# Cross-attention, self-attention and a top-two routed expert feed-forward layer

A Trainium2 kernel in raw Bass, and a series of changes to it. Each change is traced through the code, then its result is given.

The kernel handles 1024 tokens as eight tiles of 128 rows, with one instruction stream per engine in a single Block. It first attends over 1601 context rows: the PE transposes into a ring of three PSUM banks, ACT and the vector engine copy those out, and Pool builds the mask bound and adds the residual. It then runs self-attention and routing per tile, and Pool scatters every token to two expert slots in DRAM. Last it takes 23 slots of 128 rows through the expert weights with a Gelu, and Pool adds the weighted rows into `acc`. Semaphores order the engines, and the class `Steps` counts the increments that the vector engine and Pool each make and await on their own queue.

## The inputs

The reference program's inputs, by name, type and shape:

~~~text
x: float32 [16, 64, 512]
ctx_1024: float32 [16, 1601, 512]
mask_BxSxS2_ik1: int32 [16, 64, 1601]
L0_xattn_gamma: float32 [512]
L0_xattn_beta: float32 [512]
L0_attn_W_qkv: float32 [1536, 512]
L0_attn_W_out: float32 [512, 512]
L0_ffn_router_w: float32 [8, 512]
L0_ffn_expert_w1: float32 [8, 2048, 512]
L0_ffn_expert_w2: float32 [8, 512, 2048]
~~~

## The kernel

This version passes the check below. Parts that the changes do not touch are left out, as marked.

~~~python
from contextlib import ExitStack
import concourse.bass as bass
from concourse import mybir
ALU = mybir.AluOpType
ACT = mybir.ActivationFunctionType
AX = mybir.AxisListType
F32 = mybir.dt.float32
I32 = mybir.dt.int32
P = 128
BATCH, SEQ, D = 16, 64, 512
T = 1601
TILES = BATCH * SEQ // P
KC = D // P
BLK = 512
CHUNKS = -(-T // P)
T_REST = T - (CHUNKS - 1) * P
NBLK = -(-T // BLK)
EXPERTS, FFN = 8, 2048
FB = FFN // BLK
FC = FFN // P
TOP_K = 2
TOKENS = TILES * P
SLOTS = (TOP_K * TOKENS + EXPERTS * (P - 1)) // P
ROOM = TOKENS // P
PLACES = EXPERTS * ROOM + 1
SCALE = float(D) ** -0.5
EPS = 1e-5
MASKED = -9000000000000000.0
LIMIT = 2.0 ** 53
HUGE = 3.0e38
GUESS = float(0x5F3759DF)
NEWTON = 3
C_ID, C_TRI, C_ONE, C_ME, C_SPARE, C_EXP = 0, P, 2 * P, 3 * P, 3 * P + 1, 3 * P + 2
C_ROOM = C_EXP + EXPERTS
C_SLOT = C_ROOM + EXPERTS
C_END = C_SLOT + SLOTS * EXPERTS
FILLS_BLK = [2 * KC] * (NBLK - 1) + [2]
FIRST_FILL = [1 + sum(FILLS_BLK[:n]) for n in range(NBLK)]
QK_FILLS = 1 + sum(FILLS_BLK)
P_FILLS = -(-CHUNKS // 4)
FILLS = QK_FILLS + P_FILLS
BANKS = 3
def by_act(r):
    return r % 3 != 2
def upto(r, act):
    return sum(by_act(x) == act for x in range(r + 1))
def count_at(j, r, n_qk, n_all, n_r):
    if isinstance(j, int) and j == -1:
        return n_r
    if isinstance(j, int) and j == TILES - 1:
        return n_all * j + n_r
    return j * n_all + (n_qk + n_r)
def filled_at(j, r):
    return count_at(j, r, QK_FILLS, FILLS, r + 1)
def copied_at(j, r):
    act = by_act(r)
    return act, count_at(j, r, upto(QK_FILLS - 1, act), upto(FILLS - 1, act), upto(r, act))
def bank_before(j, r):
    last = isinstance(j, int) and j == TILES - 1
    if r >= BANKS and not (last and r < QK_FILLS + BANKS):
        return j, r - BANKS
    if isinstance(j, int) and j == -1:
        return None
    top = QK_FILLS if isinstance(j, int) and j == 0 else FILLS
    return j - 1, max(x for x in range(top) if x % BANKS == r % BANKS)
class Steps:
    def __init__(self, engine, semaphore):
        self.engine, self.semaphore, self.before, self.n = engine, semaphore, 0, 0
    def then_next(self, instruction):
        instruction.then_inc(self.semaphore, 1)
        self.n += 1
        self.engine.wait_ge(self.semaphore, self.before + self.n)
    def enter(self, turn, per_turn):
        self.start = self.before + self.n
        self.before, self.n, self.per_turn = turn * per_turn + self.start, 0, per_turn
    def leave(self, turns):
        assert self.n == self.per_turn, self.n
        self.before, self.n = self.start + turns * self.per_turn, 0
def build(nc, x, ctx_in, mask, gamma, beta, w_qkv, w_out, w_router, w1, w2, consts, acc):
    slots_x = nc.dram_tensor("slots_x", (PLACES * P, D), F32, kind="Internal").ap()
    slots_m = nc.dram_tensor("slots_m", (PLACES * P, 2), F32, kind="Internal").ap()
    with ExitStack() as stack:
        def sb(name, shape, dt=F32):
            return stack.enter_context(nc.sbuf_tensor(name, shape, dt))
        def sem(name):
            return stack.enter_context(nc.semaphore(name))
# ... lines 87 to 93 left out
        def view(at, *dims):
            n = 1
            for d in dims:
                n *= d
            a = arena[:, at:at + n]
            if len(dims) == 2:
                a = a.rearrange("p (a b) -> p a b", a=dims[0])
            if len(dims) == 3:
                a = a.rearrange("p (a b c) -> p a b c", a=dims[0], b=dims[1])
            return a
# ... lines 104 to 125 left out
        SELF = 29696
# ... lines 127 to 148 left out
        def rt(*dims):
            n = dims[0] * (dims[1] if len(dims) == 2 else 1)
            a = route[:, at[0]:at[0] + n]
            at[0] += n
            return a.rearrange("p (a b) -> p a b", a=dims[0]) if len(dims) == 2 else a
# ... lines 154 to 165 left out
        past, before_f, weighed = rt(SLOTS, EXPERTS), rt(SLOTS), rt(SLOTS, EXPERTS)
        taken, slot_f = rt(SLOTS), rt(SLOTS)
        slot_e, slot_at = rt(SLOTS).bitcast(I32), rt(SLOTS).bitcast(I32)
        ps = stack.enter_context(nc.psum_tensor("ps", [P, 8 * BLK], F32))
        def bank(i, n=1):
            return ps[:, i * BLK:(i + n) * BLK]
        x_in, x_rest_in, cst_in, gb_in = sem("x_in"), sem("x_rest_in"), sem("cst_in"), sem("gb_in")
        ctx_here = [[sem(f"ctx_here{i}_{b}") for b in range(NBLK)] for i in range(2)]
        mask_in = sem("mask_in")
        a_own, v_own, p_own = sem("a_own"), sem("v_own"), sem("p_own")
        xq_ready = sem("xq_ready")
        filled = sem("filled")
        copied = {True: sem("copied_by_act"), False: sem("copied_by_dve")}
# ... lines 179 to 210 left out
        h_turned, h_copied = sem("h_turned"), sem("h_copied")
        down_done, y_ready = sem("down_done"), sem("y_ready")
        added = [sem(f"added{i}") for i in range(2)]
        block = stack.enter_context(nc.Block())
        def tile_of(j):
            return res[:, bass.ds(j * D, D)]
        def carry_waits(dve):
            dve.memset(small[:, 20:21], 0.0)
        def carry_pool_waits(pool, own):
            pool.wait_ge(p_own, own.before + own.n)
            pool.tensor_tensor(small[:, 22:23], small[:, 21:22], small[:, 21:22], ALU.add).then_inc(p_own, 1)
            own.n += 1
        def place(eng, j, p, par, r):
            o = bank(NBLK + r % BANKS)
            copy = eng.copy if by_act(r) else eng.tensor_copy
            if r == 0:
                return eng.mul(xqT[par], o.rearrange("p (k t) -> p k t", k=KC), SCALE)
            if r >= QK_FILLS:
                c = 4 * (r - QK_FILLS)
                if r < QK_FILLS + 2 and not (isinstance(j, int) and j == 0):
                    eng.wait_ge(pv_block, j * NBLK)
                if c + 4 <= CHUNKS:
                    return copy(probT[:, c:c + 4, :], o.rearrange("p (c q) -> p c q", c=4))
                return copy(probT[0:T_REST, c, :], o[0:T_REST, 0:P])
            blk = max(b for b in range(NBLK) if FIRST_FILL[b] <= r)
            n = r - FIRST_FILL[blk]
            if n < 2 and not (isinstance(p, int) and p == 0 and blk < 2):
                eng.wait_ge(scored, p * NBLK + (blk - 1))
            if blk < NBLK - 1:
                return copy(ctxT[blk % 2][:, n // KC, n % KC, :], o)
            return copy(ctxT[blk % 2][:, n, :, 0:T_REST], o.rearrange("p (k t) -> p k t", k=KC)[:, :, 0:T_REST])
        @block.sync
        def _(sp):
            def load_ctx(p, h, par):
                for blk in range(NBLK):
                    if not (isinstance(p, int) and p < 2):
                        sp.wait_ge(pv_block, p * NBLK + (blk + 1 - 2 * NBLK))
                    for b in range(2):
                        src = ctx_in[bass.ds(2 * p + b, 1), :, :]
                        if blk < NBLK - 1:
                            sp.dma_start(ctxb[par][:, b, 4 * blk:4 * blk + 4, :],
                                         src[:, blk * BLK:(blk + 1) * BLK, :].rearrange("o (c p) d -> p (o c) d", p=P)
                                         ).then_inc(ctx_here[par][blk], 16)
                        else:
                            sp.dma_start(ctxb[par][0:T_REST, b, CHUNKS - 1, :],
                                         src[:, (CHUNKS - 1) * P:T, :].rearrange("o p d -> p (o d)")
                                         ).then_inc(ctx_here[par][blk], 16)
            def load_mask(p):
                sp.dma_start(mask_sb, mask[bass.ds(p * P, P), :]).then_inc(mask_in, 16)
            sp.dma_start(res[:, 0:D], x[0:P, :]).then_inc(x_in, 16)
            sp.dma_start(cst[:], consts).then_inc(cst_in, 16)
            load_ctx(0, 0, 0)
            sp.dma_start(res[:, D:].rearrange("p (t d) -> p t d", d=D),
                         x[P:, :].rearrange("(t p) d -> p t d", p=P)).then_inc(x_rest_in, 16)
            load_mask(0)
            sp.dma_start(gam, gamma.partition_broadcast(P)).then_inc(gb_in, 16)
            sp.dma_start(bet, beta.partition_broadcast(P)).then_inc(gb_in, 16)
            load_ctx(1, 0, 1)
            sp.wait_ge(bound_ready, 1)
            load_mask(1)
            with sp.Fori(1, TILES // 2) as h:
                for par in range(2):
                    p = h * 2 + par
                    sp.wait_ge(bound_ready, p)
                    load_mask(p)
                    load_ctx(p, h, par)
            sp.wait_ge(zero_set, 2)
            sp.dma_start(slots_x.rearrange("(s p) d -> p s d", p=P),
                         zeros[:].unsqueeze(1).to_broadcast([P, PLACES, D])).then_inc(zero_out, 16)
            sp.dma_start(slots_m.rearrange("(s p) d -> p s d", p=P), nobody[:]).then_inc(zero_out, 16)
            sp.dma_start(acc[TOKENS:TOKENS + P, :], zeros[:]).then_inc(acc_set, 16)
            sp.wait_ge(pv_block, NBLK * (TILES - 1))
            sp.dma_start(wqkv_sb, w_qkv.rearrange("p (j k h) -> p j k h", j=3, k=KC)).then_inc(w_in, 16)
            sp.dma_start(wo_sb, w_out.rearrange("p (k h) -> p k h", k=KC)).then_inc(w_in, 16)
            sp.dma_start(rw_sb, w_router.rearrange("p (k e) -> p k e", k=KC)).then_inc(w_in, 16)
            sp.wait_ge(pv_block, NBLK * TILES)
            sp.dma_start(w1b[0], w1[0:1, :, :].rearrange("o p (f k n) -> p (o f) k n", f=FB, k=KC)
                         ).then_inc(w1_here[0], 16)
            sp.dma_start(w2b[0], w2[0:1, :, :].rearrange("o p (c n) -> p (o c) n", c=FC)).then_inc(w2_here[0], 16)
            with sp.Fori(0, TILES) as t:
                sp.wait_ge(res2, t + 1)
                sp.dma_start(acc[bass.ds(t * P, P), :], tile_of(t)).then_inc(acc_set, 16)
            sp.wait_ge(acc_set, 16 * (TILES + 1))
            sp.wait_ge(added[0], 16 * ((SLOTS + 1) // 2))
            sp.wait_ge(added[1], 16 * (SLOTS // 2))
        @block.gpsimd
        def _(pool):
            own = Steps(pool, p_own)
            def bounds(p):
                pool.wait_ge(mask_in, p * 16 + 16)
                if not (isinstance(p, int) and p == 0):
                    pool.wait_ge(masked, p * 2)
                carry_pool_waits(pool, own)
                pool.tensor_scalar(bound, mask_sb, 0, MASKED - LIMIT, ALU.is_equal, ALU.mult).then_inc(bound_ready, 1)
            def residual(j):
                pool.wait_ge(att_ready, j + 1)
                own.then_next(pool.tensor_tensor(att, att, gam, ALU.mult))
                own.then_next(pool.tensor_tensor(att, att, bet, ALU.add))
                pool.tensor_tensor(tile_of(j), tile_of(j), att, ALU.add).then_inc(res1, 1)
            own.then_next(pool.memset(small[:, 21:22], 0.0))
            bounds(0)
            bounds(1)
            pool.wait_ge(gb_in, 32)
            with pool.Fori(0, TILES - 2) as j:
                own.enter(j, 3)
                bounds(j + 2)
                residual(j)
                own.leave(TILES - 2)
            residual(TILES - 2)
            residual(TILES - 1)
            def send(t, par):
                pool.wait_ge(pos_ready, t + 1)
                carry_pool_waits(pool, own)
                for n in range(TOP_K):
                    where = bass.IndirectOffsetOnAxis(ap=pos[par][:, n:n + 1], axis=0)
                    pool.indirect_dma_start(out=slots_x, out_offset=where, in_=xr[par], in_offset=None
                                            ).then_inc(sent, 16)
                    pool.indirect_dma_start(out=slots_m, out_offset=where, in_=meta[par][:, n, :], in_offset=None
                                            ).then_inc(sent, 16)
            pool.wait_ge(zero_out, 32)
            with pool.Fori(0, TILES // 2) as h:
                own.enter(h, 2)
                for par in range(2):
                    send(h * 2 + par, par)
                own.leave(TILES // 2)
            def add(i, h, par):
                pool.wait_ge(y_ready, i + 1)
                if par:
                    pool.wait_ge(added[0], h * 16 + 16)
                elif not (isinstance(i, int) and i == 0):
                    pool.wait_ge(added[1], h * 16)
                carry_pool_waits(pool, own)
                pool.indirect_dma_start(
                    out=acc, out_offset=bass.IndirectOffsetOnAxis(ap=gm[par].bitcast(I32)[:, 1:2], axis=0),
                    in_=yb[par], in_offset=None, compute_op=ALU.add).then_inc(added[par], 16)
            pool.wait_ge(acc_set, 16 * (TILES + 1))
            add(0, 0, 0)
            add(1, 0, 1)
            with pool.Fori(1, SLOTS // 2) as h:
                own.enter(h - 1, 2)
                for par in range(2):
                    add(h * 2 + par, h, par)
                own.leave(SLOTS // 2 - 1)
            add(SLOTS - 1, SLOTS // 2, 0)
        @block.tensor
        def _(pe):
            tp = [bank(NBLK + n) for n in range(BANKS)]
            att_ps = bank(7)
            def open_fill(j, r):
                if (prev := bank_before(j, r)) is not None:
                    act, n = copied_at(*prev)
                    pe.wait_ge(copied[act], n)
                return tp[r % BANKS]
# ... lines 364 to 406 left out
            def pv(j, par):
# ... lines 408 to 416 left out
                for c in range(CHUNKS):
# ... lines 418 to 424 left out
                    if c % 4 == 3 or c == CHUNKS - 1:
                        mm.then_inc(pv_block, 1)
            pe.wait_ge(cst_in, 16)
            qk(0, 0, 0, -1)
            qk(1, 0, 1, 0)
# ... lines 430 to 436 left out
            S, TB, QB, KB, VB, MB, CB, OB = (bank(n) for n in range(8))
            def turn_first(j, par):
                pe.wait_ge(xn_ready, j + 1)
                for k in range(KC):
                    mm = pe.transpose(TB[:, k * P:(k + 1) * P], xn[par][:, k * P:(k + 1) * P], ident)
                mm.then_inc(t1_done, 1)
            def project(j, par, which, dst, copied_out, done):
                pe.wait_ge(t1_copied, j + 1)
                if not isinstance(j, int) or j >= 1:
                    pe.wait_ge(copied_out, j)
                for hc in range(KC):
                    for k in range(KC):
                        mm = pe.matmul(dst[:, hc * P:(hc + 1) * P], wqkv_sb[:, which, k, hc * P:(hc + 1) * P],
                                       xnT[par][:, k, :], start=(k == 0), stop=(k == KC - 1))
                mm.then_inc(done, 1)
            def values(j, par):
                if not isinstance(j, int) or j >= 1:
                    pe.wait_ge(v_copied, j)
                for k in range(KC):
                    mm = pe.matmul(VB, xnT[par][:, k, :], wqkv_sb[:, 2, k, :], start=(k == 0), stop=(k == KC - 1))
                mm.then_inc(v_done, 1)
            def own_scores(j, par):
                pe.wait_ge(q_copied, j + 1)
                pe.wait_ge(k_copied, j + 1)
                if not isinstance(j, int) or j >= 1:
                    pe.wait_ge(e_done, j)
                for k in range(KC):
                    mm = pe.matmul(S[:, 0:P], qT[par][:, k, :], kT[par][:, k, :], start=(k == 0), stop=(k == KC - 1))
                mm.then_inc(s_done, 1)
            def turn_probs(j, par):
                pe.wait_ge(pr_ready, j + 1)
                pe.transpose(MB[:, 0:P], pr[par], ident).then_inc(pt_done, 1)
            def weigh(j, par):
                pe.wait_ge(pt_copied, j + 1)
                pe.wait_ge(v_copied, j + 1)
                if not isinstance(j, int) or j >= 1:
                    pe.wait_ge(ct_copied, j)
                for hc in range(KC):
                    mm = pe.matmul(CB[:, hc * P:(hc + 1) * P], vv[par][:, hc * P:(hc + 1) * P], prT,
                                   start=True, stop=True)
                mm.then_inc(ct_done, 1)
            def project_out(j):
                pe.wait_ge(ct_copied, j + 1)
                if not isinstance(j, int) or j >= 1:
                    pe.wait_ge(res2, j)
                for hc in range(KC):
                    mm = pe.matmul(OB, cT[:, hc, :], wo_sb[:, hc, :], start=(hc == 0), stop=(hc == KC - 1))
                mm.then_inc(o_done, 1)
            def turn_second(j, par, first):
                pe.wait_ge(xn2_ready, j + 1)
                pe.wait_ge(t1_copied, first)
                for k in range(KC):
                    mm = pe.transpose(TB[:, k * P:(k + 1) * P], xr[par][:, k * P:(k + 1) * P], ident)
                mm.then_inc(t2_done, 1)
            def router(j):
                pe.wait_ge(t2_copied, j + 1)
                for k in range(KC):
                    mm = pe.matmul(MB[:, P:P + EXPERTS], xrT[:, k, :], rw_sb[:, k, :],
                                   start=(k == 0), stop=(k == KC - 1))
                mm.then_inc(r_done, 1)
            def ranks(j, par):
                pe.wait_ge(picked, j + 1)
                pe.matmul(MB[:, 2 * P:2 * P + EXPERTS], before_me, both[par], start=True, stop=False)
                pe.matmul(MB[:, 2 * P:2 * P + EXPERTS], ones, cum[par], start=False, stop=True).then_inc(rank_done, 1)
            def tile_step(j, par, front, back, back2):
                if front:
                    turn_first(j + 1, 1 - par)
                own_scores(j, par)
                if front:
                    project(j + 1, 1 - par, 0, QB, q_copied, q_done)
                if back:
                    turn_second(j - 1, 1 - par, j + 2 if front else TILES)
                turn_probs(j, par)
                if front:
                    project(j + 1, 1 - par, 1, KB, k_copied, k_done)
                weigh(j, par)
                if back2:
                    ranks(j - 2, par)
                if back:
                    if back2:
                        pe.wait_ge(pos_ready, j - 1)
                    router(j - 1)
                if front:
                    values(j + 1, 1 - par)
                project_out(j)
            pe.wait_ge(w_in, 48)
            turn_first(0, 0)
            project(0, 0, 0, QB, q_copied, q_done)
# ... lines 525 to 529 left out
            with pe.Fori(1, TILES // 2 - 1) as h:
                for par in range(2):
                    tile_step(h * 2 + par, par, True, True, True)
            tile_step(TILES - 2, 0, True, True, True)
            tile_step(TILES - 1, 1, False, True, True)
            turn_second(TILES - 1, 1, TILES)
            ranks(TILES - 2, 0)
            pe.wait_ge(pos_ready, TILES - 1)
            router(TILES - 1)
            ranks(TILES - 1, 1)
            pe.matmul(bank(1)[:, 0:EXPERTS], ones, cum[TILES % 2], start=True, stop=True).then_inc(count_done, 1)
            UB, HB, YB, XB = [bank(0), bank(1), bank(2)], [bank(3), bank(4)], [bank(5), bank(6)], bank(7)
            def turn_x(i, h, par):
                pe.wait_ge(x_here[par], h * 32 + 32)
                if not isinstance(i, int) or i >= 1:
                    pe.wait_ge(x_copied, i)
                for k in range(KC):
                    mm = pe.transpose(XB[:, k * P:(k + 1) * P], xg[par][:, k * P:(k + 1) * P], ident)
                mm.then_inc(x_turned, 1)
            def up(i, par, f):
                if not (isinstance(i, int) and i == 0 and f < 3):
                    pe.wait_ge(gelu_done, i * FB + (f - 2))
                for k in range(KC):
                    mm = pe.matmul(UB[f % 3], xgT[par][:, k, :], w1b[par][:, f, k, :], start=(k == 0), stop=(k == KC - 1))
                mm.then_inc(up_done, 1)
            def turn_h(i, f):
                pe.wait_ge(gelu_done, i * FB + (f + 1))
                if not (isinstance(i, int) and i == 0 and f < 2):
                    pe.wait_ge(h_copied, i * FB + (f - 1))
                for c in range(4):
                    mm = pe.transpose(HB[f % 2][:, c * P:(c + 1) * P], hid[:, f * BLK + c * P:f * BLK + (c + 1) * P], ident)
                mm.then_inc(h_turned, 1)
            def down(i, par, f):
                pe.wait_ge(h_copied, i * FB + (f + 1))
                for c in range(4 * f, 4 * f + 4):
                    mm = pe.matmul(YB[par], hidT[:, c, :], w2b[par][:, c, :], start=(c == 0), stop=(c == FC - 1))
                if f == FB - 1:
                    mm.then_inc(down_done, 1)
            def slot(i, h, par, last=False):
                pe.wait_ge(x_copied, i + 1)
                pe.wait_ge(w1_here[par], h * 16 + 16)
# ... lines 571 to 595 left out
        def _(act):
            def copy_out(j, p, par, r):
                act.wait_ge(filled, filled_at(j, r))
                place(act, j, p, par, r).then_inc(copied[True], 1)
            def qk_copies(j, p, par):
                for r in range(QK_FILLS):
                    if by_act(r):
                        copy_out(j, p, par, r)
            def exps(j, par):
                act.wait_ge(negtop_ready, j + 1)
                nc.scalar.activation(prob, prob, ACT.Exp, bias=negtop[:, par:par + 1], scale=1.0,
                                     accum_out=rowsum[:, par:par + 1]).then_inc(exp_done, 1)
            def p_copies(j):
                for r in range(QK_FILLS, FILLS):
                    if by_act(r):
                        copy_out(j, j, 0, r)
            act.wait_ge(cst_in, 16)
            qk_copies(-1, 0, 0)
            exps(0, 0)
# ... lines 615 to 624 left out
            def copy_t1(j, par):
                act.wait_ge(t1_done, j + 1)
                if not isinstance(j, int) or j >= 2:
                    act.wait_ge(v_done, j - 1)
                act.copy(xnT[par], bank(1).rearrange("p (k t) -> p k t", k=KC)).then_inc(t1_copied, 1)
            def copy_qkv(j, par):
                for n, (done, copied_out, dst) in enumerate(((q_done, q_copied, qT), (k_done, k_copied, kT),
                                                             (v_done, v_copied, vv))):
                    act.wait_ge(done, j + 1)
                    if not isinstance(j, int) or j >= 2:
                        act.wait_ge(s_done if n < 2 else ct_done, j - 1)
                    src = bank(2 + n)
                    if n < 2:
                        src = src.rearrange("p (k t) -> p k t", k=KC)
                    act.copy(dst[par], src).then_inc(copied_out, 1)
            def own_exps(j, par):
                act.wait_ge(top_ready, j + 1)
                for b in range(2):
                    q = slice(64 * b, 64 * b + 64)
                    e = nc.scalar.activation(pr[par][q, 64 * b:64 * b + 64], bank(0)[q, 64 * b:64 * b + 64], ACT.Exp,
                                             bias=negtop[q, par:par + 1], scale=SCALE,
                                             accum_out=rowsum[q, par:par + 1])
                e.then_inc(e_done, 1)
            def gate_exp(j, par):
                act.wait_ge(picked, j + 1)
                nc.scalar.activation(ratio[par], ratio[par], ACT.Exp).then_inc(ratio_ready, 1)
            copy_t1(0, 0)
# ... lines 652 to 675 left out
            def load_w1(e, par):
                act.dma_start(w1b[par], w1[bass.ds(e, 1), :, :].rearrange("o p (f k n) -> p (o f) k n", f=FB, k=KC)
                              ).then_inc(w1_here[par], 16)
            def load_w2(e, par):
                act.dma_start(w2b[par], w2[bass.ds(e, 1), :, :].rearrange("o p (c n) -> p (o c) n", c=FC)
                              ).then_inc(w2_here[par], 16)
            def expert(i):
                return act.value_load(slot_e[0:1, bass.ds(i, 1)], min_val=0, max_val=EXPERTS - 1)
            def gelus(i):
                for f in range(FB):
                    act.wait_ge(up_done, i * FB + (f + 1))
                    if not (isinstance(i, int) and i == 0):
                        act.wait_ge(h_turned, i * FB + (f - FB + 1))
                    nc.scalar.activation(hid[:, f * BLK:(f + 1) * BLK], bank(f % 3), ACT.Gelu).then_inc(gelu_done, 1)
            def load_x(i, h, par):
                row = act.value_load(slot_at[0:1, bass.ds(i, 1)], min_val=0, max_val=(PLACES - 1) * P)
                if not (isinstance(i, int) and i < 2):
                    act.wait_ge(x_turned, i - 1)
                    act.wait_ge(added[par], h * 16)
                act.dma_start(xg[par], slots_x[bass.ds(row, P), :]).then_inc(x_here[par], 16)
                act.dma_start(gm[par], slots_m[bass.ds(row, P), :]).then_inc(x_here[par], 16)
            act.wait_ge(slot_ready, 1)
            act.wait_ge(sent, 16 * 2 * TOP_K * TILES)
            load_x(0, 0, 0)
            load_x(1, 0, 1)
            e = expert(1)
            load_w1(e, 1)
            load_w2(e, 1)
            gelus(0)
            load_w1(expert(2), 0)
            with act.Fori(0, (SLOTS - 3) // 2) as h:
                for par in range(2):
                    i = h * 2 + par
                    e = expert(i + 2)
                    act.wait_ge(down_done, i + 1)
                    load_w2(e, par)
                    gelus(i + 1)
                    load_x(i + 2, h + 1, par)
                    load_w1(expert(i + 3), 1 - par)
            for i in range(SLOTS - 3, SLOTS - 1):
                if i + 2 < SLOTS:
                    e = expert(i + 2)
                    act.wait_ge(down_done, i + 1)
                    load_w2(e, i % 2)
                gelus(i + 1)
                if i + 2 < SLOTS:
                    load_x(i + 2, i // 2 + 1, i % 2)
                if i + 3 < SLOTS:
                    load_w1(expert(i + 3), (i + 1) % 2)
        @block.vector
        def _(dve):
            own = Steps(dve, v_own)
            def rsqrt_start(v, variance):
                own.then_next(dve.tensor_scalar(v, variance, EPS, None, ALU.add))
                own.then_next(dve.tensor_scalar(rstd.bitcast(I32), v.bitcast(I32), -0.5, GUESS, ALU.mult, ALU.add))
            def rsqrt_step(v):
                own.then_next(dve.scalar_tensor_tensor(out=half, in0=rstd, scalar=rstd, in1=v,
                                                       op0=ALU.mult, op1=ALU.mult))
                own.then_next(dve.tensor_scalar(half, half, -0.5, 1.5, ALU.mult, ALU.add))
                own.then_next(dve.tensor_tensor(rstd, rstd, half, ALU.mult))
            def moments(src):
                carry_waits(dve)
                own.then_next(dve.bn_stats(stats, src))
                carry_waits(dve)
                own.then_next(dve.bn_aggr(mv, stats))
            NORM = 2 + 2 + 3 * NEWTON
            def normalize(dst, src):
                moments(src)
                rsqrt_start(var, mv[:, 1:2])
                for _ in range(NEWTON):
                    rsqrt_step(var)
                return dve.tensor_scalar(dst, src, mv[:, 0:1], rstd, ALU.subtract, ALU.mult)
            def queries(p):
                if not isinstance(p, int) or p >= 1:
                    dve.wait_ge(filled, filled_at(p - 2 if not isinstance(p, int) or p > 1 else -1, 0))
                normalize(xq, tile_of(p)).then_inc(xq_ready, 1)
            def softmax(j, par):
                dve.wait_ge(bound_ready, j + 1)
                if not isinstance(j, int) or j >= 1:
                    dve.wait_ge(filled, filled_at(j - 1, FILLS - 1))
                for n, (a, b) in enumerate(((0, 2 * BLK), (2 * BLK, T))):
                    dve.wait_ge(scored, j * NBLK + (2 * n + 2))
                    dve.scalar_tensor_tensor(out=prob[:, a:b], in0=bound[:, a:b], scalar=LIMIT, in1=ps[:, a:b],
                                             op0=ALU.add, op1=ALU.min).then_inc(masked, 1)
                dve.wait_ge(masked, j * 2 + 2)
                own.then_next(dve.tensor_reduce(top, prob, AX.X, ALU.max))
                dve.tensor_scalar(negtop[:, par:par + 1], top, -1.0, None, ALU.mult).then_inc(negtop_ready, 1)
            def attended(j, par):
                dve.wait_ge(pv_block, j * NBLK + NBLK)
                own.then_next(dve.reciprocal(inv, rowsum[:, par:par + 1]))
                if not isinstance(j, int) or j >= 1:
                    dve.wait_ge(res1, j)
                dve.tensor_scalar(att, bank(7), inv, None, ALU.mult).then_inc(att_read, 1)
                dve.wait_ge(att_read, j + 1)
            def attended_norm(part):
                if part == 0:
                    moments(att)
                if part == 1:
                    rsqrt_start(var, mv[:, 1:2])
                if 2 <= part < 2 + NEWTON:
                    rsqrt_step(var)
                if part == 2 + NEWTON:
                    dve.tensor_scalar(att, att, mv[:, 0:1], rstd, ALU.subtract, ALU.mult).then_inc(att_ready, 1)
            def copies(j, p, par, rs):
                for r in rs:
                    if not by_act(r):
                        dve.wait_ge(filled, filled_at(j, r))
                        place(dve, j, p, par, r).then_inc(copied[False], 1)
            dve.wait_ge(x_in, 16)
            queries(0)
            dve.memset(zeros[:], 0.0).then_inc(zero_set, 1)
            own.then_next(dve.memset(nobody[:, :, 0], 0.0))
            dve.wait_ge(cst_in, 16)
            dve.tensor_scalar(nobody[:, :, 1].bitcast(I32), nobody[:, :, 0], spare, None, ALU.add
                              ).then_inc(zero_set, 1)
            copies(-1, 0, 0, range(QK_FILLS))
            dve.wait_ge(x_rest_in, 16)
            queries(1)
            softmax(0, 0)
            copies(0, 1, 1, range(FILLS))
            with dve.Fori(0, TILES // 2 - 1) as h:
                own.enter(h, 2 * (NORM + 1 + 1 + NORM))
                for par in range(2):
# ... lines 799 to 815 left out
            def first_norm(j, par):
                dve.wait_ge(res1, j + 1)
                if not isinstance(j, int) or j >= 2:
                    dve.wait_ge(t1_done, j - 1)
                normalize(xn[par], tile_of(j)).then_inc(xn_ready, 1)
            def tops(j, par):
                dve.wait_ge(s_done, j + 1)
                for b in range(2):
                    q = slice(64 * b, 64 * b + 64)
                    own.then_next(dve.tensor_reduce(top[q, :], bank(0)[q, 64 * b:64 * b + 64], AX.X, ALU.max))
                dve.tensor_scalar(negtop[:, par:par + 1], top, -SCALE, None, ALU.mult).then_inc(top_ready, 1)
            def probs(j, par):
                dve.wait_ge(e_done, j + 1)
                own.then_next(dve.reciprocal(inv, rowsum[:, par:par + 1]))
                dve.tensor_scalar(pr[par], pr[par], inv, None, ALU.mult).then_inc(pr_ready, 1)
            def copy_pt(j):
                dve.wait_ge(pt_done, j + 1)
                if not isinstance(j, int) or j >= 1:
                    dve.wait_ge(ct_done, j)
                dve.tensor_copy(prT, bank(5)[:, 0:P]).then_inc(pt_copied, 1)
            def copy_ct(j):
                dve.wait_ge(ct_done, j + 1)
                if not isinstance(j, int) or j >= 1:
                    dve.wait_ge(o_done, j)
                dve.tensor_copy(cT, bank(6).rearrange("p (k t) -> p k t", k=KC)).then_inc(ct_copied, 1)
            def copy_t2(j):
                dve.wait_ge(t2_done, j + 1)
                if not isinstance(j, int) or j >= 1:
                    dve.wait_ge(r_done, j)
                dve.tensor_copy(xrT, bank(1).rearrange("p (k t) -> p k t", k=KC)).then_inc(t2_copied, 1)
            def route_first(j, par):
                dve.wait_ge(r_done, j + 1)
# ... lines 848 to 859 left out
                own.then_next(dve.tensor_tensor(ratio[par], best[:, 1:2], best[:, 0:1], ALU.subtract))
                own.then_next(dve.tensor_tensor(both[par], pick[par][0], pick[par][1], ALU.add))
                dve.tensor_tensor(cum[1 - par], cum[par], both[par], ALU.add).then_inc(picked, 1)
            FIRST_STEPS = 1 + 5 * TOP_K + 1 + 2
            def route_second(j, par):
                dve.wait_ge(rank_done, j + 1)
                own.then_next(dve.tensor_tensor(rank, bank(5)[:, 2 * P:2 * P + EXPERTS], room_at, ALU.add))
                for n in range(TOP_K):
                    own.then_next(dve.tensor_tensor(tmp, pick[par][n], rank, ALU.mult))
                    own.then_next(dve.tensor_reduce(posf, tmp, AX.X, ALU.add))
                    own.then_next(dve.tensor_copy(pos[par][:, n:n + 1], posf))
                    own.then_next(dve.tensor_copy(meta_i[par][:, n, 1:2], token))
                dve.wait_ge(ratio_ready, j + 1)
                own.then_next(dve.tensor_scalar(low, ratio[par], 1.0, None, ALU.add))
                own.then_next(dve.reciprocal(meta[par][:, 0, 0:1], low))
                own.then_next(dve.tensor_tensor(meta[par][:, 1, 0:1], ratio[par], meta[par][:, 0, 0:1], ALU.mult))
                dve.tensor_scalar(token, token, float(P), None, ALU.add).then_inc(pos_ready, 1)
                dve.wait_ge(pos_ready, j + 1)
            SECOND_STEPS = 1 + 4 * TOP_K + 3
            def second_norm(j, par):
                dve.wait_ge(o_done, j + 1)
                dve.tensor_tensor(tile_of(j), bank(7), tile_of(j), ALU.add).then_inc(res2, 1)
                dve.wait_ge(res2, j + 1)
                if not isinstance(j, int) or j >= 2:
                    dve.wait_ge(sent, j * (16 * 2 * TOP_K) - 16 * 2 * TOP_K)
                normalize(xr[par], tile_of(j)).then_inc(xn2_ready, 1)
            def tile_step(j, par, front, back, back2):
                tops(j, par)
                probs(j, par)
                if back:
                    copy_t2(j - 1)
                copy_pt(j)
                if front:
                    first_norm(j + 2, par)
                copy_ct(j)
                if back2:
                    route_second(j - 2, par)
                if back:
                    route_first(j - 1, 1 - par)
                second_norm(j, par)
# ... lines 900 to 903 left out
            attended(TILES - 1, 1)
            for part in range(3 + NEWTON):
                attended_norm(part)
            tile_step(0, 0, True, False, False)
            tile_step(1, 1, True, True, False)
            with dve.Fori(1, TILES // 2 - 1) as h:
                own.enter(h - 1, 2 * (2 + 1 + 2 * NORM + FIRST_STEPS + SECOND_STEPS))
                for par in range(2):
                    tile_step(h * 2 + par, par, True, True, True)
                own.leave(TILES // 2 - 2)
            for j in range(TILES - 2, TILES):
                tile_step(j, j % 2, False, True, True)
            copy_t2(TILES - 1)
            route_second(TILES - 2, 0)
            route_first(TILES - 1, 1)
            route_second(TILES - 1, 1)
# ... lines 920 to 934 left out
            own.then_next(dve.tensor_tensor(slot_f, slot_f, taken, ALU.subtract))
            dve.tensor_scalar(slot_at, slot_f, float(PLACES - 1), float(P), ALU.min, ALU.mult).then_inc(slot_ready, 1)
            def copy_x(i, par):
                dve.wait_ge(x_turned, i + 1)
                dve.tensor_copy(xgT[par], bank(7).rearrange("p (k t) -> p k t", k=KC)).then_inc(x_copied, 1)
            def copy_h(i, f):
                dve.wait_ge(h_turned, i * FB + (f + 1))
                if not isinstance(i, int) or i >= 1:
                    if f == 0:
                        dve.wait_ge(down_done, i)
                dve.tensor_copy(hidT[:, 4 * f:4 * f + 4, :], bank(3 + f % 2).rearrange("p (c t) -> p c t", c=4)
                                ).then_inc(h_copied, 1)
            def copy_y(i, h, par):
                dve.wait_ge(down_done, i + 1)
                if not isinstance(i, int) or i >= 2:
                    dve.wait_ge(added[par], h * 16)
                dve.wait_ge(x_here[par], h * 32 + 32)
                dve.tensor_scalar(yb[par], bank(5 + par), gm[par][:, 0:1], None, ALU.mult).then_inc(y_ready, 1)
            def slot(i, h, par, last=False):
                for f in range(FB):
                    copy_h(i, f)
                if not last:
                    copy_x(i + 1, 1 - par)
                copy_y(i, h, par)
# ... lines 959 to 965 left out
def kernel(x, ctx_1024, mask_BxSxS2_ik1, L0_xattn_gamma, L0_xattn_beta, L0_attn_W_qkv, L0_attn_W_out,
# ... lines 967 to 995 left out
    args = [nc.dram_tensor(k, v.shape, mybir.dt.from_np(v.dtype), kind="ExternalInput").ap() for k, v in a.items()]
    out = nc.dram_tensor("out_0", (TOKENS + P, D), F32, kind="ExternalOutput").ap()
# ... lines 998 to 1001 left out
~~~

## The check

Each version is built for the chip and then run in the instruction-level simulator with its race detector on. The run must end, and the outputs must be finite and agree with the reference within bounds. A version can fail by a data race (a PSUM bank conflict among them), a semaphore race, a deadlock, NaN or inf, wrong values, a read of memory that it has not written, or a refusal by the build. The simulator fills memory that was never written with NaN and refuses most reads of bytes that still belong to an earlier tile.

## Change 1, to the kernel above

~~~diff
--- before.py
+++ after.py
@@ -320,7 +320,6 @@
             residual(TILES - 1)
             def send(t, par):
                 pool.wait_ge(pos_ready, t + 1)
-                carry_pool_waits(pool, own)
                 for n in range(TOP_K):
                     where = bass.IndirectOffsetOnAxis(ap=pos[par][:, n:n + 1], axis=0)
                     pool.indirect_dma_start(out=slots_x, out_offset=where, in_=xr[par], in_offset=None
@@ -329,10 +328,8 @@
                                             ).then_inc(sent, 16)
             pool.wait_ge(zero_out, 32)
             with pool.Fori(0, TILES // 2) as h:
-                own.enter(h, 2)
                 for par in range(2):
                     send(h * 2 + par, par)
-                own.leave(TILES // 2)
             def add(i, h, par):
                 pool.wait_ge(y_ready, i + 1)
                 if par:
~~~

The change removes the `carry_pool_waits` call from `send`, together with the `own.enter` and `own.leave` around its loop. Two things are to be checked: whether each indirect DMA in `send` starts only after `pos_ready` shows its `pos`, `xr` and `meta` written, and whether the `p_own` values that `carry_pool_waits` later awaits in `add` equal the increments actually made.

In `send` the line `pool.wait_ge(pos_ready, t + 1)` now stands directly before the four indirect DMAs. The last computing instruction of `route_second` raises `pos_ready`, and each earlier write of `pos[par]` and `meta[par]` there goes through `own.then_next`, which waits for it on `v_own`. `xr[par]` is older: `turn_second` waits for `xn2_ready`, and `router`, `route_first` and `ranks` follow from it before `rank_done` lets `route_second` start. The Trainium skill's page "DMA: Bandwidth & Descriptors" puts a DMA's semaphore wait on the issuing sequencer, before dispatch, so the Pool wait holds all four.

For `p_own`, the memset, `bounds(0)` and `bounds(1)` make 3 increments, the loop makes 6 × 3 = 18, and the last two `residual` calls make 4, which is 25. The send loop now neither increments `p_own` nor moves `own`. So `add(0, 0, 0)` awaits 25, the first two `add` calls reach 27, ten turns of 2 reach 47, and the last `add` awaits 47. Awaited values and increments agree.

Verdict: it passes the check.

Result: the version passed the check.

## Change 2, to the kernel above

~~~diff
--- before.py
+++ after.py
@@ -274,15 +274,15 @@
                     sp.wait_ge(bound_ready, p)
                     load_mask(p)
                     load_ctx(p, h, par)
+            sp.wait_ge(pv_block, NBLK * (TILES - 1))
+            sp.dma_start(wqkv_sb, w_qkv.rearrange("p (j k h) -> p j k h", j=3, k=KC)).then_inc(w_in, 16)
+            sp.dma_start(wo_sb, w_out.rearrange("p (k h) -> p k h", k=KC)).then_inc(w_in, 16)
+            sp.dma_start(rw_sb, w_router.rearrange("p (k e) -> p k e", k=KC)).then_inc(w_in, 16)
             sp.wait_ge(zero_set, 2)
             sp.dma_start(slots_x.rearrange("(s p) d -> p s d", p=P),
                          zeros[:].unsqueeze(1).to_broadcast([P, PLACES, D])).then_inc(zero_out, 16)
             sp.dma_start(slots_m.rearrange("(s p) d -> p s d", p=P), nobody[:]).then_inc(zero_out, 16)
             sp.dma_start(acc[TOKENS:TOKENS + P, :], zeros[:]).then_inc(acc_set, 16)
-            sp.wait_ge(pv_block, NBLK * (TILES - 1))
-            sp.dma_start(wqkv_sb, w_qkv.rearrange("p (j k h) -> p j k h", j=3, k=KC)).then_inc(w_in, 16)
-            sp.dma_start(wo_sb, w_out.rearrange("p (k h) -> p k h", k=KC)).then_inc(w_in, 16)
-            sp.dma_start(rw_sb, w_router.rearrange("p (k e) -> p k e", k=KC)).then_inc(w_in, 16)
             sp.wait_ge(pv_block, NBLK * TILES)
             sp.dma_start(w1b[0], w1[0:1, :, :].rearrange("o p (f k n) -> p (o f) k n", f=FB, k=KC)
                          ).then_inc(w1_here[0], 16)
@@ -440,15 +440,17 @@
                 for k in range(KC):
                     mm = pe.transpose(TB[:, k * P:(k + 1) * P], xn[par][:, k * P:(k + 1) * P], ident)
                 mm.then_inc(t1_done, 1)
-            def project(j, par, which, dst, copied_out, done):
-                pe.wait_ge(t1_copied, j + 1)
-                if not isinstance(j, int) or j >= 1:
-                    pe.wait_ge(copied_out, j)
-                for hc in range(KC):
+            def project(j, par, which, dst, copied_out, done, hcs=range(KC)):
+                if 0 in hcs:
+                    pe.wait_ge(t1_copied, j + 1)
+                    if not isinstance(j, int) or j >= 1:
+                        pe.wait_ge(copied_out, j)
+                for hc in hcs:
                     for k in range(KC):
                         mm = pe.matmul(dst[:, hc * P:(hc + 1) * P], wqkv_sb[:, which, k, hc * P:(hc + 1) * P],
                                        xnT[par][:, k, :], start=(k == 0), stop=(k == KC - 1))
-                mm.then_inc(done, 1)
+                if KC - 1 in hcs:
+                    mm.then_inc(done, 1)
             def values(j, par):
                 if not isinstance(j, int) or j >= 1:
                     pe.wait_ge(v_copied, j)
@@ -460,6 +462,8 @@
                 pe.wait_ge(k_copied, j + 1)
                 if not isinstance(j, int) or j >= 1:
                     pe.wait_ge(e_done, j)
+                if not isinstance(j, int) or j >= 3:
+                    pe.wait_ge(picked, j - 1)
                 for k in range(KC):
                     mm = pe.matmul(S[:, 0:P], qT[par][:, k, :], kT[par][:, k, :], start=(k == 0), stop=(k == KC - 1))
                 mm.then_inc(s_done, 1)
@@ -496,8 +500,8 @@
                 mm.then_inc(r_done, 1)
             def ranks(j, par):
                 pe.wait_ge(picked, j + 1)
-                pe.matmul(MB[:, 2 * P:2 * P + EXPERTS], before_me, both[par], start=True, stop=False)
-                pe.matmul(MB[:, 2 * P:2 * P + EXPERTS], ones, cum[par], start=False, stop=True).then_inc(rank_done, 1)
+                pe.matmul(S[:, P:P + EXPERTS], before_me, both[par], start=True, stop=False)
+                pe.matmul(S[:, P:P + EXPERTS], ones, cum[par], start=False, stop=True).then_inc(rank_done, 1)
             def tile_step(j, par, front, back, back2):
                 if front:
                     turn_first(j + 1, 1 - par)
@@ -508,7 +512,7 @@
                     turn_second(j - 1, 1 - par, j + 2 if front else TILES)
                 turn_probs(j, par)
                 if front:
-                    project(j + 1, 1 - par, 1, KB, k_copied, k_done)
+                    project(j + 1, 1 - par, 1, KB, k_copied, k_done, range(2, KC))
                 weigh(j, par)
                 if back2:
                     ranks(j - 2, par)
@@ -533,9 +537,10 @@
             tile_step(TILES - 2, 0, True, True, True)
             tile_step(TILES - 1, 1, False, True, True)
             turn_second(TILES - 1, 1, TILES)
+            router(TILES - 1)
+            pe.wait_ge(pos_ready, TILES - 2)
             ranks(TILES - 2, 0)
             pe.wait_ge(pos_ready, TILES - 1)
-            router(TILES - 1)
             ranks(TILES - 1, 1)
             pe.matmul(bank(1)[:, 0:EXPERTS], ones, cum[TILES % 2], start=True, stop=True).then_inc(count_done, 1)
             UB, HB, YB, XB = [bank(0), bank(1), bank(2)], [bank(3), bank(4)], [bank(5), bank(6)], bank(7)
@@ -863,7 +868,7 @@
             FIRST_STEPS = 1 + 5 * TOP_K + 1 + 2
             def route_second(j, par):
                 dve.wait_ge(rank_done, j + 1)
-                own.then_next(dve.tensor_tensor(rank, bank(5)[:, 2 * P:2 * P + EXPERTS], room_at, ALU.add))
+                own.then_next(dve.tensor_tensor(rank, bank(0)[:, P:P + EXPERTS], room_at, ALU.add))
                 for n in range(TOP_K):
                     own.then_next(dve.tensor_tensor(tmp, pick[par][n], rank, ALU.mult))
                     own.then_next(dve.tensor_reduce(posf, tmp, AX.X, ALU.add))
~~~

The change moves the weight loads ahead of the `zero_set` wait, gives `project` a column-block range, and moves the rank sums from `MB` to `S`. Two things are to be checked: whether `route_second` has read the rank columns of `S` before a later `own_scores` writes that bank, and whether all `KC` blocks of `KB` are written for each tile before `k_done` rises.

In `tile_step`, `ranks(j - 2, par)` writes `S[:, P:P + EXPERTS]`, and `pe.wait_ge(pos_ready, j - 1)` still stands before `router(j - 1)`. That count is reached at the end of `route_second(j - 2)`, whose read of `bank(0)` was awaited through `own.then_next`. The PE comes to `own_scores(j + 1)` only behind that wait, so the rank columns have been read.

`KC` is 4, so `KB` holds four blocks of 128 columns. The one call on `KB` in `tile_step` passes `range(2, KC)`: it writes blocks 2 and 3, columns 256 to 511, and because `KC - 1` is in that range it still raises `k_done`. `copy_qkv` then copies the whole of `bank(3)` into `kT[par]`.

The Fori and `tile_step(TILES - 2, 0, True, True, True)` project tiles 3 to 7 this way, and blocks 0 and 1 keep older contents of the bank. `own_scores` sums all four blocks, so two of its four terms use keys that are not the tile's. Every wait is met, and the attention weights come out wrong.

Verdict: it gives wrong values.

Result: the version gave wrong values.

~~~text
output 0 (16, 64, 512): relative error 2.243e-01 (under 2e-2 is asked for); farthest at (8, 10, 77): 2.1158347129821777 for -1.8755252361297607
~~~

## Change 3, to the kernel above

~~~diff
--- before.py
+++ after.py
@@ -692,6 +692,7 @@
                 if not (isinstance(i, int) and i < 2):
                     act.wait_ge(x_turned, i - 1)
                     act.wait_ge(added[par], h * 16)
+                row = act.value_load(slot_at[0:1, bass.ds(i, 1)], min_val=0, max_val=(PLACES - 1) * P)
                 act.dma_start(xg[par], slots_x[bass.ds(row, P), :]).then_inc(x_here[par], 16)
                 act.dma_start(gm[par], slots_m[bass.ds(row, P), :]).then_inc(x_here[par], 16)
             act.wait_ge(slot_ready, 1)
@@ -706,17 +707,15 @@
             with act.Fori(0, (SLOTS - 3) // 2) as h:
                 for par in range(2):
                     i = h * 2 + par
-                    e = expert(i + 2)
                     act.wait_ge(down_done, i + 1)
-                    load_w2(e, par)
+                    load_w2(expert(i + 2), par)
                     gelus(i + 1)
                     load_x(i + 2, h + 1, par)
                     load_w1(expert(i + 3), 1 - par)
             for i in range(SLOTS - 3, SLOTS - 1):
+                act.wait_ge(down_done, i + 1)
                 if i + 2 < SLOTS:
-                    e = expert(i + 2)
-                    act.wait_ge(down_done, i + 1)
-                    load_w2(e, i % 2)
+                    load_w2(expert(i + 2), i % 2)
                 gelus(i + 1)
                 if i + 2 < SLOTS:
                     load_x(i + 2, i // 2 + 1, i % 2)
~~~

The change adds a second `value_load` of `row` after the waits in `load_x`, reads `expert(i + 2)` after the `down_done` wait, and makes that wait unconditional in the closing loop. Two things are to be checked: whether `down_done` can reach `SLOTS - 1` before `gelus(SLOTS - 1)` runs, and whether both DMAs in `load_x` use the `slot_at` entry of slot `i`.

`SLOTS` is (2 × 1024 + 8 × 127) // 128 = 23 and `FB` is 4, so at i = 21 the closing loop now waits for `down_done` at 22 before `gelus(22)`. The 22nd increment is made in `down(21, par, 3)`, which waits for `h_copied` at 88. `copy_h(21, 3)` waits for `h_turned` at 88, and `turn_h(21, 3)` for `gelu_done` at 88. Slots 0 to 21 give 22 × 4 = 88, and `gelus(21)` was issued at i = 20, ahead of the new wait. The PE's slot 22 opens on `x_copied` at 23, which the vector engine raises after `copy_h(21, 3)`. Nothing on this path asks for `gelus(22)`, and the Fori and i = 20 already make the same wait ahead of `gelus(i + 1)`.

In `load_x` both `value_load` lines read `slot_at[0:1, bass.ds(i, 1)]` with the same i, and the second result is the `row` in both `act.dma_start` lines. The instruction that writes `slot_at` raises `slot_ready`, and `act.wait_ge(slot_ready, 1)` precedes the first `load_x`. Both DMAs therefore take slot i's entry. `expert(i + 2)` keeps its index behind the wait.

Verdict: it passes the check.

Result: the version passed the check.

## Change 4, on top of change 3

~~~diff
--- before.py
+++ after.py
@@ -169,7 +169,7 @@
         ps = stack.enter_context(nc.psum_tensor("ps", [P, 8 * BLK], F32))
         def bank(i, n=1):
             return ps[:, i * BLK:(i + n) * BLK]
-        x_in, x_rest_in, cst_in, gb_in = sem("x_in"), sem("x_rest_in"), sem("cst_in"), sem("gb_in")
+        x_in, cst_in, gb_in = sem("x_in"), sem("cst_in"), sem("gb_in")
         ctx_here = [[sem(f"ctx_here{i}_{b}") for b in range(NBLK)] for i in range(2)]
         mask_in = sem("mask_in")
         a_own, v_own, p_own = sem("a_own"), sem("v_own"), sem("p_own")
@@ -214,12 +214,11 @@
         block = stack.enter_context(nc.Block())
         def tile_of(j):
             return res[:, bass.ds(j * D, D)]
-        def carry_waits(dve):
-            dve.memset(small[:, 20:21], 0.0)
-        def carry_pool_waits(pool, own):
-            pool.wait_ge(p_own, own.before + own.n)
-            pool.tensor_tensor(small[:, 22:23], small[:, 21:22], small[:, 21:22], ALU.add).then_inc(p_own, 1)
-            own.n += 1
+        def apart(engine):
+            if engine is nc.vector:
+                engine.memset(small[:, 20:21], 0.0)
+            else:
+                engine.tensor_tensor(small[:, 22:23], small[:, 21:22], small[:, 21:22], ALU.add)
         def place(eng, j, p, par, r):
             o = bank(NBLK + r % BANKS)
             copy = eng.copy if by_act(r) else eng.tensor_copy
@@ -261,7 +260,7 @@
             sp.dma_start(cst[:], consts).then_inc(cst_in, 16)
             load_ctx(0, 0, 0)
             sp.dma_start(res[:, D:].rearrange("p (t d) -> p t d", d=D),
-                         x[P:, :].rearrange("(t p) d -> p t d", p=P)).then_inc(x_rest_in, 16)
+                         x[P:, :].rearrange("(t p) d -> p t d", p=P)).then_inc(x_in, 16)
             load_mask(0)
             sp.dma_start(gam, gamma.partition_broadcast(P)).then_inc(gb_in, 16)
             sp.dma_start(bet, beta.partition_broadcast(P)).then_inc(gb_in, 16)
@@ -300,7 +299,7 @@
                 pool.wait_ge(mask_in, p * 16 + 16)
                 if not (isinstance(p, int) and p == 0):
                     pool.wait_ge(masked, p * 2)
-                carry_pool_waits(pool, own)
+                apart(pool)
                 pool.tensor_scalar(bound, mask_sb, 0, MASKED - LIMIT, ALU.is_equal, ALU.mult).then_inc(bound_ready, 1)
             def residual(j):
                 pool.wait_ge(att_ready, j + 1)
@@ -312,7 +311,7 @@
             bounds(1)
             pool.wait_ge(gb_in, 32)
             with pool.Fori(0, TILES - 2) as j:
-                own.enter(j, 3)
+                own.enter(j, 2)
                 bounds(j + 2)
                 residual(j)
                 own.leave(TILES - 2)
@@ -320,7 +319,6 @@
             residual(TILES - 1)
             def send(t, par):
                 pool.wait_ge(pos_ready, t + 1)
-                carry_pool_waits(pool, own)
                 for n in range(TOP_K):
                     where = bass.IndirectOffsetOnAxis(ap=pos[par][:, n:n + 1], axis=0)
                     pool.indirect_dma_start(out=slots_x, out_offset=where, in_=xr[par], in_offset=None
@@ -329,17 +327,14 @@
                                             ).then_inc(sent, 16)
             pool.wait_ge(zero_out, 32)
             with pool.Fori(0, TILES // 2) as h:
-                own.enter(h, 2)
                 for par in range(2):
                     send(h * 2 + par, par)
-                own.leave(TILES // 2)
             def add(i, h, par):
                 pool.wait_ge(y_ready, i + 1)
                 if par:
                     pool.wait_ge(added[0], h * 16 + 16)
                 elif not (isinstance(i, int) and i == 0):
                     pool.wait_ge(added[1], h * 16)
-                carry_pool_waits(pool, own)
                 pool.indirect_dma_start(
                     out=acc, out_offset=bass.IndirectOffsetOnAxis(ap=gm[par].bitcast(I32)[:, 1:2], axis=0),
                     in_=yb[par], in_offset=None, compute_op=ALU.add).then_inc(added[par], 16)
@@ -347,10 +342,8 @@
             add(0, 0, 0)
             add(1, 0, 1)
             with pool.Fori(1, SLOTS // 2) as h:
-                own.enter(h - 1, 2)
                 for par in range(2):
                     add(h * 2 + par, h, par)
-                own.leave(SLOTS // 2 - 1)
             add(SLOTS - 1, SLOTS // 2, 0)
         @block.tensor
         def _(pe):
@@ -688,7 +681,6 @@
                         act.wait_ge(h_turned, i * FB + (f - FB + 1))
                     nc.scalar.activation(hid[:, f * BLK:(f + 1) * BLK], bank(f % 3), ACT.Gelu).then_inc(gelu_done, 1)
             def load_x(i, h, par):
-                row = act.value_load(slot_at[0:1, bass.ds(i, 1)], min_val=0, max_val=(PLACES - 1) * P)
                 if not (isinstance(i, int) and i < 2):
                     act.wait_ge(x_turned, i - 1)
                     act.wait_ge(added[par], h * 16)
@@ -733,9 +725,9 @@
                 own.then_next(dve.tensor_scalar(half, half, -0.5, 1.5, ALU.mult, ALU.add))
                 own.then_next(dve.tensor_tensor(rstd, rstd, half, ALU.mult))
             def moments(src):
-                carry_waits(dve)
+                apart(nc.vector)
                 own.then_next(dve.bn_stats(stats, src))
-                carry_waits(dve)
+                apart(nc.vector)
                 own.then_next(dve.bn_aggr(mv, stats))
             NORM = 2 + 2 + 3 * NEWTON
             def normalize(dst, src):
@@ -788,7 +780,7 @@
             dve.tensor_scalar(nobody[:, :, 1].bitcast(I32), nobody[:, :, 0], spare, None, ALU.add
                               ).then_inc(zero_set, 1)
             copies(-1, 0, 0, range(QK_FILLS))
-            dve.wait_ge(x_rest_in, 16)
+            dve.wait_ge(x_in, 32)
             queries(1)
             softmax(0, 0)
             copies(0, 1, 1, range(FILLS))
@@ -906,10 +898,10 @@
             tile_step(0, 0, True, False, False)
             tile_step(1, 1, True, True, False)
             with dve.Fori(1, TILES // 2 - 1) as h:
-                own.enter(h - 1, 2 * (2 + 1 + 2 * NORM + FIRST_STEPS + SECOND_STEPS))
+                own.enter(h, 2 * (2 + 1 + 2 * NORM + FIRST_STEPS + SECOND_STEPS))
                 for par in range(2):
                     tile_step(h * 2 + par, par, True, True, True)
-                own.leave(TILES // 2 - 2)
+                own.leave(TILES // 2 - 1)
             for j in range(TILES - 2, TILES):
                 tile_step(j, j % 2, False, True, True)
             copy_t2(TILES - 1)
~~~

The change replaces both carry helpers with `apart`, drops it from `send` and `add`, merges `x_rest_in` into `x_in`, removes one `value_load`, and renumbers a vector loop's `own` turns. Two things are to be checked: whether `x_in` at 16 means that `res[:, 0:D]` has landed, and whether the `v_own` values awaited in and after that loop equal the increments made.

Two sync loads now add 16 each to `x_in`: the one into `res[:, 0:D]` and the one into `res[:, D:]`. Between them stand the load of `cst` and `load_ctx(0, 0, 0)`, whose wait is skipped for p below 2, so sync issues the second load without waiting for the first or for any reader. The vector engine opens with `dve.wait_ge(x_in, 16)` and then reads tile 0 in `queries(0)`.

The Trainium skill's page "DMA: Bandwidth & Descriptors" says that engines finish separately and that two DMAs in flight on one semaphore can fill each other's count. Increments of the second load can thus complete the 16 while part of `res[:, 0:D]` is still missing. This is a semaphore race. The wait for 32 is sound, since 32 needs both loads.

The loop numbering is a second fault. `h` starts at 1, so `own.enter(h, ...)` sets the base one whole turn of 110 above the increments made. The `x_in` wait comes first, at the head of the vector program.

Verdict: it fails with a semaphore race.

Result: the version failed with a semaphore race.

~~~text
SemaphoreRace: SP (I-62) increments semaphore 100:x_in from 16 to 32 and is not ordered after DVE (I-3197)'s wait for it >= 16, which can be met by SP (I-52) (incremented it to 16) and also by this update: on hardware the wait may pass after either.
~~~

## Change 5, to the kernel above

~~~diff
--- before.py
+++ after.py
@@ -907,10 +907,10 @@
             tile_step(0, 0, True, False, False)
             tile_step(1, 1, True, True, False)
             with dve.Fori(1, TILES // 2 - 1) as h:
-                own.enter(h - 1, 2 * (2 + 1 + 2 * NORM + FIRST_STEPS + SECOND_STEPS))
+                own.enter(h, 2 * (2 + 1 + 2 * NORM + FIRST_STEPS + SECOND_STEPS))
                 for par in range(2):
                     tile_step(h * 2 + par, par, True, True, True)
-                own.leave(TILES // 2 - 2)
+                own.leave(TILES // 2 - 1)
             for j in range(TILES - 2, TILES):
                 tile_step(j, j % 2, False, True, True)
             copy_t2(TILES - 1)
~~~

The change passes `h` instead of `h - 1` to `own.enter` in the vector engine's `tile_step` loop, and `TILES // 2 - 1` instead of `TILES // 2 - 2` to `own.leave`. Two things are to be checked: whether each turn's `v_own` waits name values that the increments made by then reach, and whether the count set by `own.leave` equals the increments of the turns run.

`NORM` is 2 + 2 + 9 = 13, `FIRST_STEPS` is 14 and `SECOND_STEPS` is 12, so one turn makes 2 × (2 + 1 + 26 + 14 + 12) = 110 increments of `v_own`. `enter` sets `before` to `turn * per_turn + self.start`. The loop is `dve.Fori(1, TILES // 2 - 1)`, so `h` is 1 in its first turn and `before` is `start` + 110, although only `start` increments exist. `tops(2, 0)` is first: its first `tensor_reduce` brings `v_own` to `start` + 1, and `then_next` then waits for `start` + 111.

`own` is `Steps(dve, v_own)`, so the missing 110 would come from vector instructions behind that wait. The vector engine waits for itself. ACT's `own_exps` then lacks the third `top_ready`, the PE's `turn_probs` the third `pr_ready`, Pool's `send` the first `pos_ready`, and sync the third `res2`.

The loop has turns 1 and 2, which add 220. `own.leave(TILES // 2 - 1)` sets `start` + 330, so waits after the loop would be 110 too high as well. The wait inside the first turn deadlocks before that.

Verdict: it deadlocks.

Result: the version deadlocked.

~~~text
DeadlockException: Deadlock detected!
simulate(): machine quiescent with 12 timeline(s) still parked — deadlock:
  Core 0: DVE waits for an instruction of its own.
  The program has branches, so an instruction said to be still to come may never run.
  Core 0: DVE is stuck at I-4123 (TensorReduce, kernel.py:825): v_own (Sem114) is 326 and must be >= 436. DVE I-4117 (TensorReduce, kernel.py:825) adds 1 on each pass of its loop, and DVE is stuck in that loop at I-4123; 250 more instructions would add to it.
  Core 0: PL is stuck at I-336 (RegisterAlu, just before kernel.py:221): pos_ready (Sem159) is 0 and must be >= 1. DVE I-4262 (TensorScalarPtr, kernel.py:876) would add 1, but comes 69 instructions after I-4123, where DVE is stuck; 5 more instructions would add to it.
[cut]
~~~

## Change 6, to the kernel above

~~~diff
--- before.py
+++ after.py
@@ -789,7 +789,7 @@
             dve.tensor_scalar(nobody[:, :, 1].bitcast(I32), nobody[:, :, 0], spare, None, ALU.add
                               ).then_inc(zero_set, 1)
             copies(-1, 0, 0, range(QK_FILLS))
-            dve.wait_ge(x_rest_in, 16)
+            dve.wait_ge(x_in, 32)
             queries(1)
             softmax(0, 0)
             copies(0, 1, 1, range(FILLS))
@@ -907,10 +907,10 @@
             tile_step(0, 0, True, False, False)
             tile_step(1, 1, True, True, False)
             with dve.Fori(1, TILES // 2 - 1) as h:
-                own.enter(h - 1, 2 * (2 + 1 + 2 * NORM + FIRST_STEPS + SECOND_STEPS))
+                own.enter(h, 2 * (2 + 1 + 2 * NORM + FIRST_STEPS + SECOND_STEPS))
                 for par in range(2):
                     tile_step(h * 2 + par, par, True, True, True)
-                own.leave(TILES // 2 - 2)
+                own.leave(TILES // 2 - 1)
             for j in range(TILES - 2, TILES):
                 tile_step(j, j % 2, False, True, True)
             copy_t2(TILES - 1)
~~~

The change makes the vector engine wait for `x_in` at 32 instead of `x_rest_in` at 16 before `queries(1)`, and renumbers the `own` turns of its `tile_step` loop. Two things are to be checked: whether `x_in` reaches 32 and then shows `res[:, D:]` loaded, and whether the `v_own` values awaited in and after that loop equal the increments made.

In the sync block, printed whole, one line adds to `x_in`: `sp.dma_start(res[:, 0:D], x[0:P, :]).then_inc(x_in, 16)`. The load into `res[:, D:]` still ends in `.then_inc(x_rest_in, 16)`. `x_in` therefore stops at 16, and `dve.wait_ge(x_in, 32)` before `queries(1)` cannot pass.

`softmax(0, 0)` stands behind that wait. ACT's `exps(0, 0)` needs `negtop_ready` at 1 from it. Pool has finished `bounds(0)`, and in `bounds(1)` it waits for `masked` at 2, also from `softmax(0, 0)`. Sync has passed `sp.wait_ge(bound_ready, 1)`, and in its Fori it waits for `bound_ready` at 2, which `bounds(1)` would raise. None of these adds to `x_in`, so the kernel deadlocks.

The loop numbering is a second fault. A turn makes 2 × (2 + 1 + 26 + 14 + 12) = 110 increments, and `own.enter(h, ...)` with `h` starting at 1 puts the first awaited value 110 too high; `own.leave(TILES // 2 - 1)` counts three turns where two run. The vector engine never gets that far.

Verdict: it deadlocks.

Result: the version deadlocked.

~~~text
DeadlockException: Deadlock detected!
simulate(): machine quiescent with 8 timeline(s) still parked — deadlock:
  The program has branches, so an instruction said to be still to come may never run.
  Core 0: DVE is stuck at I-3282 (EventSemaphore, just before kernel.py:218): x_in (Sem100) is 16 and must be >= 32. Everything found on this core that adds to it has run; SP I-52 (DMACopy, kernel.py:260) is the last in program order.
  Core 0: SP is stuck at I-5141 (FusedRegOps, just before kernel.py:259): bound_ready (Sem121) is 1 and must be >= 2. PL I-268 (TensorScalarPtr, kernel.py:304) would add 1, but comes 2 instructions after I-266, where PL is stuck; 1 more instruction would add to it.
[cut]
~~~
